# Reordering of the Winograd weight-combination steps (sum, high part, low part) and of neighbouring weight and low-rank work on the Scalar and Vector engines, batches 0 to 2

A Trainium2 kernel in raw Bass, reviewed for correctness before it was run.

## The reference

~~~python
import numpy as np
import jax
import jax.numpy as jnp
def _softmax(x, axis=-1):
    return jax.nn.softmax(x, axis=axis)
def _gelu(x):
    return jax.nn.gelu(x, approximate=True)
def _silu(x):
    return jax.nn.silu(x)
def _sigmoid(x):
    return jax.nn.sigmoid(x)
def _layernorm(x, axis=-1, eps=1e-05):
    m = jnp.mean(x, axis=axis, keepdims=True)
    v = jnp.var(x, axis=axis, keepdims=True)
    return (x - m) / jnp.sqrt(v + eps)
def _scatter_add(tgt, idx, src, axis=0):
    return tgt.at[idx].add(src)
def _segment_sum(src, seg, n):
    return jax.ops.segment_sum(src, seg, n)
kernel_name = 'mk_cond_resid_d2_seqx_r4_1578d0'
def setup_inputs(seed: int=0):
    np.random.seed(seed)
    _w = jnp.asarray
    def _rec_inputs():
        import jax
        import jax.numpy as jnp
        _rk = jax.random.key(seed)
        x = 7.22e-05 + 1 * jax.random.normal(jax.random.fold_in(_rk, 1), (8, 256, 1024), jnp.float32)
        _lenS = 256 - jax.random.randint(jax.random.fold_in(_rk, 7), (8,), 0, max(1, 256 // 4) + 1, jnp.int32)
        _lenS2 = 256 - jax.random.randint(jax.random.fold_in(_rk, 8), (8,), 0, max(1, 256 // 4) + 1, jnp.int32)
        condB_coeff = 0.00219231 + 0.0100837 * jax.random.normal(jax.random.fold_in(_rk, 11), (8,), jnp.float32)
        itok_B_0_23 = jax.random.randint(jax.random.fold_in(_rk, 13), (8,), 0, 24, jnp.int32)
        _validS = jnp.arange(256)[None, :] < _lenS[:, None]
        _validS2 = jnp.arange(256)[None, :] < _lenS2[:, None]
        _causal = jnp.tril(jnp.ones((256, 256), dtype=bool))
        mask_Bx4096x4096_ik1 = jnp.where(jnp.ones((8, 1024, 1024), dtype=bool), 1, 0).astype(jnp.int32)
        return (x, condB_coeff, itok_B_0_23, mask_Bx4096x4096_ik1)
    x, condB_coeff, itok_B_0_23, mask_Bx4096x4096_ik1 = _rec_inputs()
    def _L0_cond_setup():
        import jax, jax.numpy as jnp
        import numpy as np
        B, S, D_IN, D_OUT = (4, 128, 1024, 1024)
        key = jax.random.key(seed)
        k1, k2, k3, k4, k5 = jax.random.split(key, 5)
        hidden_states = jax.random.normal(k1, (B, S, D_IN), dtype=jnp.float32)
        W = jax.random.normal(k2, (D_OUT, D_IN), dtype=jnp.float32) * 0.02
        b = jax.random.normal(k3, (D_OUT,), dtype=jnp.float32) * 0.02
        coeff = jax.random.normal(k4, (B,), dtype=jnp.float32) * 0.01
        mask = jax.random.randint(k5, (B, D_IN, D_OUT), 0, 2, dtype=jnp.int32)
        return {'hidden_states': hidden_states, 'W': W, 'b': b, 'coeff': coeff, 'mask': mask}
    _L0_cond_all = _L0_cond_setup()
    _L0_cond_in = {k: v for k, v in _L0_cond_all.items() if k in ('W', 'b')}
    del _L0_cond_all
    def _L1_cond_setup():
        import jax, jax.numpy as jnp
        import numpy as np
        R = 16
        ALPHA = 32
        SCALING = ALPHA / R
        SLOTS = 32
        IN_F = 1024
        OUT_F = 1024
        B, T = (8, 256)
        key = jax.random.key(seed)
        k1, k2, k3, k4, k5, k6 = jax.random.split(key, 6)
        x = jax.random.normal(k1, (B, T, IN_F), dtype=jnp.float32)
        adapter_mapping = jax.random.randint(k2, (B,), 0, SLOTS, dtype=jnp.int32)
        W = jax.random.normal(k3, (OUT_F, IN_F), dtype=jnp.float32) * 0.02
        b = jax.random.normal(k4, (OUT_F,), dtype=jnp.float32) * 0.02
        lora_As = jax.random.normal(k5, (SLOTS, IN_F, R), dtype=jnp.float32) * 0.02
        lora_Bs = jax.random.normal(k6, (SLOTS, R, OUT_F), dtype=jnp.float32) * 0.02
        return {'x': x, 'adapter_mapping': adapter_mapping, 'W': W, 'b': b, 'lora_As': lora_As, 'lora_Bs': lora_Bs}
    _L1_cond_all = _L1_cond_setup()
    _L1_cond_in = {k: v for k, v in _L1_cond_all.items() if k in ('W', 'b', 'lora_As', 'lora_Bs')}
    del _L1_cond_all
    return {'x': x, 'condB_coeff': condB_coeff, 'itok_B_0_23': itok_B_0_23, 'mask_Bx4096x4096_ik1': mask_Bx4096x4096_ik1, 'L0_cond_W': _L0_cond_in['W'], 'L0_cond_b': _L0_cond_in['b'], 'L1_cond_W': _L1_cond_in['W'], 'L1_cond_b': _L1_cond_in['b'], 'L1_cond_lora_As': _L1_cond_in['lora_As'], 'L1_cond_lora_Bs': _L1_cond_in['lora_Bs']}
def reference(x, condB_coeff, itok_B_0_23, mask_Bx4096x4096_ik1, L0_cond_W, L0_cond_b, L1_cond_W, L1_cond_b, L1_cond_lora_As, L1_cond_lora_Bs):
    import jax
    import jax.numpy as jnp
    def _L0_cond_ref(hidden_states, W, b, coeff, mask):
        import jax, jax.numpy as jnp
        import numpy as np
        B, S, D_IN, D_OUT = (4, 128, 1024, 1024)
        output = jnp.einsum('bsi,oi->bso', hidden_states, W) + b
        sign = (2 * mask - 1).astype(hidden_states.dtype)
        diff = jnp.einsum('bsi,bio->bso', hidden_states, sign)
        return output + diff * coeff[:, None, None]
    def _L1_cond_ref(x, adapter_mapping, W, b, lora_As, lora_Bs):
        import jax, jax.numpy as jnp
        import numpy as np
        R = 16
        ALPHA = 32
        SCALING = ALPHA / R
        SLOTS = 32
        IN_F = 1024
        OUT_F = 1024
        B, T = (8, 256)
        base_out = jnp.einsum('bti,oi->bto', x, W) + b
        A = lora_As[adapter_mapping]
        Bm = lora_Bs[adapter_mapping]
        lora_h = jnp.einsum('bti,bir->btr', x, A)
        lora_out = jnp.einsum('btr,bro->bto', lora_h, Bm)
        return base_out + lora_out * SCALING
    x = x + _L0_cond_ref(x, L0_cond_W, L0_cond_b, condB_coeff, mask_Bx4096x4096_ik1)
    x = x + _L1_cond_ref(x, itok_B_0_23, L1_cond_W, L1_cond_b, L1_cond_lora_As, L1_cond_lora_Bs)
    return x
_drawn_inputs = setup_inputs
def setup_inputs(seed=0):
    import zlib
    import numpy as np
    out = dict(_drawn_inputs(seed))
    spreads = {}
    factors = {'L0_cond_b': 3.411, 'L1_cond_b': 4.716}
    for name, (base, spread) in spreads.items():
        noise = np.random.default_rng([zlib.crc32(name.encode()), seed]).standard_normal(out[name].shape)
        drawn = base * np.exp(spread * noise) if base else spread * noise
        out[name] = jnp.asarray(drawn.astype(out[name].dtype))
    for name, factor in factors.items():
        out[name] = (out[name] * factor).astype(out[name].dtype)
    return out
~~~

## The kernel before

This version passed the check below.

Parts that the change does not touch are left out, as marked.

~~~python
from contextlib import ExitStack
import concourse.bass as bass
from concourse import mybir
ALU = mybir.AluOpType
ACT = mybir.ActivationFunctionType
F32 = mybir.dt.float32
F32R = mybir.dt.float32r
I32 = mybir.dt.int32
P = 128
BANK = 512
RING = 6
SCALING = 2.0
def cond_residual_two_layers(nc, x, cols, slot_ids, mask, w0, w1, b1, lora_a, lora_b, out):
    NB, XG, _, PAIR, T = x.shape
    KT = XG * PAIR
    D = KT * P
    SLOTS, _, _, R = lora_a.shape
    ST = T // P
    HALF = D // 2
    HT = KT // 2
    HALVED = 4
    FIRST = 2
    B_HI, B_ALL = 6 * R, 7 * R
    assert PAIR * T == BANK == HALF and PAIR == 2 and ST == 2 and XG == 4 and R == 16
    assert HT < RING < KT and FIRST == 2 and NB > FIRST + 1
    Y11, Y21, Y12, Y22 = range(4)
    S1, S4, V12, S3, S2 = 1, 2, 4, 5, 6
    Y_ORDER = (Y11, S3, V12, Y22, S1, S2, S4)
    W11, W12, W21, W22, T1, T2, T4 = range(7)
    T3 = W12
    T_SUMS = [(T1, k) for k in range(HT)] + [(T3, 0), (T2, 0), (T3, 1), (T2, 1), (T4, 0), (T4, 1)]
    T_ORDER = [(T1, 0), (T1, 1)] + [(t, c) for c in range(2) for t in (T2, T3, T4)]
    with ExitStack() as ctx:
        def sb(name, shape, dt):
            return ctx.enter_context(nc.sbuf_tensor(name, shape, dt))
        def sem(name):
            return ctx.enter_context(nc.semaphore(name))
        ident = sb("ident", [P, P], F32)
        cols_all = sb("cols_all", [P, NB + KT], F32)
        coeff_all, b0_cols = cols_all[:, 0:NB], cols_all[:, NB:NB + KT]
        coeff_two = sb("coeff_two", [P, NB], F32)
        coeff_neg = sb("coeff_neg", [P, NB], F32)
        ids = sb("ids", [1, NB], I32)
        a_raw = sb("a_raw", [P, KT + HT, R], F32)
        a_parts = sb("a_parts", [P, KT + HT, 2, R], F32R)
        h_stack = sb("h_stack", [P, T], F32R)
        b_tmp = sb("b_tmp", [P, HALF], F32R)
        w1_at = nc.sbuf_top - 2 * 7 * HT * HALF * 4
        w1_size = 7 * HT * HALF * 4
        w1_raw = [nc.alloc_sbuf_tensor_at(f"w1_raw{n}", [P, 7, HT, HALF], F32, offset=w1_at + n * w1_size) for n in range(2)]
        w1_two = [nc.alloc_sbuf_tensor_at(f"w1_two{n}", [P, 7, HT, HALF], F32R, offset=w1_at + n * w1_size) for n in range(2)]
        ring_at = w1_at - 2 * RING * D * 4
        ring_raw = nc.alloc_sbuf_tensor_at("ring_raw", [P, 2, RING, D], F32, offset=ring_at)
        ring = nc.alloc_sbuf_tensor_at("ring", [P, 2, RING, D], F32R, offset=ring_at)
        wc_hi, wc_lo = ring[:, 0], ring[:, 1]
        w0_at, sums, mask_at = ring_raw[:, 0], ring_raw[:, 1], ring_raw[:, 1].bitcast(I32)
        x_at = ring_at - KT * 2 * T * 4
        x_both = nc.alloc_sbuf_tensor_at("x_both", [P, XG, 2, PAIR, T], F32, offset=x_at)
        x_two = nc.alloc_sbuf_tensor_at("x_two", [P, XG, 2, PAIR, T], F32R, offset=x_at)
        x_raw = x_both[:, :, 1]
        y_at = x_at - 7 * HT * 2 * P * 4
        y_raw = nc.alloc_sbuf_tensor_at("y_raw", [P, 7, HT, 2, P], F32, offset=y_at)
        y_two = nc.alloc_sbuf_tensor_at("y_two", [P, 7, HT, 2, P], F32R, offset=y_at)
        b_at = y_at - D * 4
        b_raw = nc.alloc_sbuf_tensor_at("b_raw", [P, D], F32, offset=b_at)
        b_stack = nc.alloc_sbuf_tensor_at("b_stack", [P, D], F32R, offset=b_at)
        z_at = b_at - ST * D * 4
        z_rows = nc.alloc_sbuf_tensor_at("z_rows", [P, ST, D], F32, offset=z_at)
        b1_raw = nc.alloc_sbuf_tensor_at("b1_raw", [KT, P], F32, offset=z_at)
        b1_parts = nc.alloc_sbuf_tensor_at("b1_parts", [KT, 2, P], F32R, offset=z_at + P * 4)
        fill_ones = nc.alloc_sbuf_tensor_at("fill_ones", [P, T], F32, offset=z_at + BANK * 4)
        fill_zeros = nc.alloc_sbuf_tensor_at("fill_zeros", [P, D], F32, offset=z_at + D * 4)
        assert nc.sbuf_base <= z_at, (nc.sbuf_base, z_at)
        banks = [ctx.enter_context(nc.psum_tensor(f"bank{j}", [P, BANK], F32)) for j in range(8)]
        SETS = ((5, 6, 7, 0), (1, 2, 3, 4))
        cols_in = sem("cols_in")
        ids_in = sem("ids_in")
        b1_in = sem("b1_in")
        w0_first = [sem(f"w0_first{u}") for u in range(HALVED)]
        mask_first = [sem(f"mask_first{u}") for u in range(HALVED)]
        x_in = [sem(f"x_in{g}") for g in range(XG)]
        w0_in = [sem(f"w0_in{j}") for j in range(RING)]
        ring_in = [sem(f"ring_in{j}") for j in range(RING)]
        w1_in = [sem(f"w1_in{k}") for k in range(KT)]
        w22_in = [sem(f"w22_in{c}") for c in range(2)]
        w21_in = [sem(f"w21_in{c}") for c in range(2)]
        a_in = sem("a_in")
        b_in = sem("b_in")
        z_out = [sem(f"z_out{s}") for s in range(ST)]
        ident_zero = sem("ident_zero")
        ident_done = sem("ident_done")
        coeff_done = sem("coeff_done")
        fill_done = sem("fill_done")
        stacks_set = sem("stacks_set")
        w0_diag = sem("w0_diag")
        w1_diag = sem("w1_diag")
        t_diag = sem("t_diag")
        b1_hi_done = sem("b1_hi_done")
        b1_lo_done = sem("b1_lo_done")
        b1_done = sem("b1_done")
        a_diff_done = sem("a_diff_done")
        a_hi_done = sem("a_hi_done")
        a_lo_done = sem("a_lo_done")
        b_hi_done = sem("b_hi_done")
        b_tmp_done = sem("b_tmp_done")
        b_lo_done = sem("b_lo_done")
        w1_hi_done = sem("w1_hi_done")
        w1_lo_done = sem("w1_lo_done")
        w12_copied = sem("w12_copied")
        t_sum_done = sem("t_sum_done")
        t_hi_done = sem("t_hi_done")
        t_lo_done = sem("t_lo_done")
        x_hi_done = sem("x_hi_done")
        x_lo_done = sem("x_lo_done")
        sum_done = sem("sum_done")
        wc_hi_done = sem("wc_hi_done")
        wc_lo_done = sem("wc_lo_done")
        block_used = sem("block_used")
        y_full = sem("y_full")
        y_copied = sem("y_copied")
        y_sum_done = sem("y_sum_done")
        s_done = sem("s_done")
        y_hi_done = sem("y_hi_done")
        y_lo_done = sem("y_lo_done")
        h_full = sem("h_full")
        h_hi_done = sem("h_hi_done")
        h_lo_done = sem("h_lo_done")
# ... lines 128 to 194 left out
        def t_count(t, c):
            return T_ORDER.index((t, c)) + 1
        def t_raw(t):
            return w1_raw[0][:, T4] if t == T3 else w1_raw[1][:, t]
        def z_rows_of(b, i):
            return ((1, 1), (1, 0), (0, 0), (0, 1))[i] if winograd(b) else (i // 2, i % 2)
# ... lines 201 to 210 left out
        X, V, W, Y = range(4)
        block = ctx.enter_context(nc.Block())
        @block.sync
        def _(sp):
# ... lines 215 to 260 left out
            for b in range(1, NB):
# ... lines 262 to 269 left out
                if b < FIRST:
                    for c in range(2):
                        load_quarter(T2, c, 1, w22_in[c])
                for u in range(RING, KT):
                    load_weights(b, u)
                if b < FIRST:
                    load_lora(b)
                    for c in range(2):
                        load_quarter(T4, c, 0, w21_in[c])
        @block.gpsimd
        def _(pool):
# ... lines 281 to 358 left out
        def _(pe):
# ... lines 360 to 509 left out
            def layer1_winograd(b):
                def whole(i, q, j, start):
                    pe.wait_ge(y_lo_done, y_parts(b, q))
                    if j in (T1, T2, T3, T4):
                        pe.wait_ge(t_lo_done, t_count(j, 1))
                    for k in range(HT):
# ... lines 516 to 519 left out
                whole(X, Y11, W11, True).then_inc(p_full, 1)
                whole(V, S3, T3, True).then_inc(p_full, 1)
                whole(W, V12, W21, True)
                pe.wait_ge(p_copied, copied + 2)
                whole(V, Y22, T4, False)
                pe.wait_ge(y_lo_done, y_parts(b, S1))
                pe.wait_ge(y_sum_done, KT * (b - 1) + HT + 1)
                winograd_low_rank(b)
                whole(Y, S1, T1, True).then_inc(p_full, 1)
                pe.wait_ge(p_copied, copied + 1)
                whole(X, S2, T2, False).then_inc(p_full, 1)
                close(b, W)
                close(b, V)
# ... lines 533 to 555 left out
        def _(act):
            def weights_high(b, k):
                e = entry(b, k)
                for lo, hi in ((0, HALF), (HALF, D)) if b == 0 and k < HALVED else ((0, D),):
# ... lines 560 to 568 left out
            def w12_copy(k):
                act.wait_ge(w1_in[k], 16)
                act.activation(t_raw(T3)[:, k, :], w1_raw[1][:, W12, k, :], ACT.Copy).then_inc(w12_copied, 1)
            def t_high(t, c):
                act.wait_ge(t_sum_done, t_sums(t, PAIR * c + 1 if t == T1 else c))
                if t == T3:
                    act.wait_ge(w12_read, 1)
                elif t == T4:
                    act.wait_ge(t_lo_done, t_count(T3, c))
                ks = slice(PAIR * c, PAIR * (c + 1))
                act.activation(w1_two[0][:, t, ks, :], t_raw(t)[:, ks, :], ACT.Copy).then_inc(t_hi_done, 1)
# ... lines 580 to 585 left out
                act.activation(y_two[:, y_rows(o), o % HT, 0, :], by_rows(first_bank(o)), ACT.Identity,
                               bias=b0_cols[:, o:o + 1]).then_inc(y_hi_done, 1)
            def y_copy(b, o):
                act.wait_ge(y_full, y_count(b, o))
                act.activation(y_raw[:, y_rows(o), o % HT, 1, :], by_rows(layer0_bank(b, o)[:, T:2 * T]), ACT.Identity,
                               bias=b0_cols[:, o:o + 1]).then_inc(y_copied, 1)
            def y_high_pair(b, g):
                act.wait_ge(y_sum_done, KT * (b - 1) + PAIR * (g + 1))
                o = PAIR * g
                ks = slice(o % HT, o % HT + PAIR)
                act.activation(y_two[:, y_rows(o), ks, 0, :], y_raw[:, y_rows(o), ks, 1, :],
                               ACT.Copy).then_inc(y_hi_done, 1)
            def y_high(b, n):
                if n in (Y11, V12, Y22):
                    act.wait_ge(y_sum_done, KT * (b - 1) + (HT if n == Y11 else KT))
                else:
                    act.wait_ge(s_done, s_count(b, n))
                at = S4 if n == V12 else S2 if n == S3 else n
                act.activation(y_two[:, n, :, 0, :], y_raw[:, at, :, 1, :], ACT.Copy).then_inc(y_hi_done, 1)
            def h_high(b):
                act.wait_ge(h_full, b + 1)
                hs = h_bank(b)[:].rearrange("p (s n t) -> p n s t", s=ST, n=2)
                for lo, hi, n in ((0, 2 * R, 0), (2 * R, 4 * R, 1), (B_HI, B_ALL, 0)):
                    act.activation(by_rows(h_stack[lo:hi, :]), hs[0:hi - lo, n], ACT.Copy,
                                   scale=SCALING).then_inc(h_hi_done, 1)
            def p_copy(b, n):
                i, to = ((X, W), (V, X), (X, Y))[n]
                act.wait_ge(p_full, 4 * (b - FIRST) + (1, 2, 4)[n])
                s, _ = z_rows_of(b, to)
                act.wait_ge(z_out[s], 16 * b)
                act.activation(z_piece(b, to), layer1_bank(b, i)[:], ACT.Copy).then_inc(p_copied, 1)
            def z_copy(b, i):
                act.wait_ge(z_full, 4 * b + z_place(b, i))
                s, _ = z_rows_of(b, i)
                need(act, z_out[s], 16 * b)
                act.activation(z_piece(b, i), layer1_bank(b, i)[:], ACT.Copy).then_inc(z_done, 1)
            def store(b, s, lo=0, hi=D):
                for i in range(4):
                    rows, n = z_rows_of(b, i)
                    if rows == s and lo <= n * HALF < hi:
                        z_read(act, b, i)
                act.dma_start(out_v[b, s][:, lo:hi], z_rows[:, s, lo:hi]).then_inc(z_out[s], 16)
            def lora_a_high(b):
                act.wait_ge(a_diff_done, b + 1)
                need(act, h_full, b)
                act.activation(a_parts[:, :, 0, :], a_raw[:], ACT.Copy).then_inc(a_hi_done, 1)
            def lora_b_high(b):
                act.wait_ge(b_in, 16 * (b + 1))
                act.activation(b_stack[0:B_HI, :], b_raw[0:B_HI, :], ACT.Copy).then_inc(b_hi_done, 1)
            def lora_b_copy(b, n):
                need(act, b_lo_done, 2 * b + n)
                act.activation(b_tmp[B_HI:B_ALL, :], b_raw[B_HI:B_ALL, n * HALF:(n + 1) * HALF],
                               ACT.Copy).then_inc(b_tmp_done, 1)
            act.dma_start(cols_all[:], cols).then_inc(cols_in, 16)
            g = pair(0, 0)
            act.dma_start(x_raw[:, g], x[0, g]).then_inc(x_in[g], 16)
            act.wait_ge(fill_done, 2)
            act.activation(h_stack[B_HI:P, :], fill_ones[B_HI:P, :], ACT.Copy).then_inc(stacks_set, 1)
            act.activation(b_stack[B_HI:P, :], fill_zeros[B_HI:P, :], ACT.Copy).then_inc(stacks_set, 1)
            x_high(0, 0)
            act.wait_ge(coeff_done, 2)
            weights_high(0, 0)
            x_high(0, 1)
            act.dma_start(ids[:], slot_ids).then_inc(ids_in, 16)
            act.dma_start(b1_raw[:], b1).then_inc(b1_in, 16)
            weights_high(0, 1)
            for u in range(2, HT):
                x_high(0, u)
                weights_high(0, u)
            act.wait_ge(cols_in, 16)
            w1_high(0)
            w12_copy(0)
            for o in range(HT):
                y_high_first(o)
            w1_high(1)
            w12_copy(1)
            w1_high(2)
            w12_copy(2)
            w1_high(3)
            w12_copy(3)
            for u in range(HT, KT):
                weights_high(0, u)
            lora_a_high(0)
            w1_high(HT)
            lora_b_high(0)
            for o in range(HT, KT):
                y_high_first(o)
            lora_b_copy(0, 0)
            for k in range(HT + 1, KT):
                w1_high(k)
            lora_b_copy(0, 1)
            weights_high(1, 0)
            x_high(1, 0)
            x_high(1, 1)
            weights_high(1, 1)
            x_high(1, 2)
            x_high(1, 3)
            h_high(0)
            weights_high(1, 2)
            weights_high(1, 3)
            for i in range(4):
                z_copy(0, i)
            for u in range(HT, KT - 1):
                weights_high(1, u)
            store(0, 0)
            store(0, 1)
            t_high(T1, 0)
            for o in range(HT - 1):
                y_copy(1, o)
            weights_high(1, KT - 1)
            y_copy(1, HT - 1)
            y_high_pair(1, 0)
            y_high_pair(1, 1)
            t_high(T1, 1)
            lora_b_high(1)
            lora_b_copy(1, 0)
            lora_a_high(1)
            for o in range(HT, KT):
                y_copy(1, o)
            y_high_pair(1, 2)
            y_high_pair(1, 3)
            lora_b_copy(1, 1)
            t_high(T2, 0)
            for u in range(3):
                weights_high(2, u)
            h_high(1)
            weights_high(2, 3)
            for g in range(XG):
                x_high(2, g)
            t_high(T3, 0)
            z_copy(1, 0)
            weights_high(2, 4)
            z_copy(1, 1)
            t_high(T4, 0)
            weights_high(2, 5)
            z_copy(1, 2)
            t_high(T2, 1)
            t_high(T3, 1)
            z_copy(1, 3)
            weights_high(2, KT - 2)
            store(1, 0)
            store(1, 1)
            y_copy(2, 0)
            y_copy(2, 1)
            weights_high(2, KT - 1)
            y_copy(2, 2)
            y_copy(2, 3)
            y_high(2, Y11)
            y_high(2, S3)
            t_high(T4, 1)
            lora_a_high(2)
            for o in range(HT, KT):
                y_copy(2, o)
            y_high(2, V12)
            y_high(2, Y22)
            lora_b_high(2)
            lora_b_copy(2, 0)
            p_copy(2, 0)
            y_high(2, S1)
            p_copy(2, 1)
            y_high(2, S2)
            y_high(2, S4)
            lora_b_copy(2, 1)
            def next_high(b):
                if b + 1 < NB:
                    weights_high(b + 1, 0)
                    weights_high(b + 1, 1)
                    x_high(b + 1, 0)
                    x_high(b + 1, 1)
                h_high(b)
                if b + 1 < NB:
                    weights_high(b + 1, PAIR)
                    x_high(b + 1, 2)
                    x_high(b + 1, 3)
                p_copy(b, 2)
                if b + 1 < NB:
                    weights_high(b + 1, HT - 1)
                    weights_high(b + 1, HT)
                    weights_high(b + 1, HT + 1)
            next_high(FIRST)
            for b in range(FIRST + 1, NB):
                weights_high(b, KT - 2)
                store(b - 1, 0)
                store(b - 1, 1)
                for o in range(HT):
                    y_copy(b, o)
                weights_high(b, KT - 1)
                y_high(b, Y11)
                y_high(b, S3)
                lora_b_high(b)
                lora_b_copy(b, 0)
                lora_a_high(b)
                for o in range(HT, KT):
                    y_copy(b, o)
                y_high(b, V12)
                y_high(b, Y22)
                lora_b_copy(b, 1)
                p_copy(b, 0)
                y_high(b, S1)
                p_copy(b, 1)
                y_high(b, S2)
                y_high(b, S4)
                next_high(b)
            store(NB - 1, 0, 0, HALF)
            store(NB - 1, 1)
            store(NB - 1, 0, HALF, D)
            for s in range(ST):
                act.wait_ge(z_out[s], 16 * (NB + 1 - s))
        @block.vector
        def _(dve):
            def weights_sum(b, k, h=None):
                e = entry(b, k)
                lo, hi = (0, D) if h is None else (HALF * h, HALF * (h + 1))
                if h == 0:
                    dve.wait_ge(mask_first[k], 16)
                else:
                    mask_landed(dve, e)
                if has_diagonal(b, k):
                    dve.wait_ge(w0_diag, diagonals(b, k) if h is None else diagonals(b, k, h))
                elif h == 0:
                    dve.wait_ge(w0_first[k], 16)
                else:
                    w0_landed(dve, e)
                dve.scalar_tensor_tensor(out=sums[:, e % RING, lo:hi], in0=mask_at[:, e % RING, lo:hi],
                                         scalar=coeff_two[:, b:b + 1], in1=w0_at[:, e % RING, lo:hi],
                                         op0=ALU.mult, op1=ALU.add).then_inc(sum_done, 1)
            def weights_low(b, k, h=None):
                lo, hi = (0, D) if h is None else (HALF * h, HALF * (h + 1))
                n = parts(b, k) if h is None else parts(b, k, h)
                dve.wait_ge(wc_hi_done, n)
                dve.wait_ge(sum_done, n)
                e = entry(b, k)
                dve.scalar_tensor_tensor(out=wc_lo[:, e % RING, lo:hi], in0=sums[:, e % RING, lo:hi],
                                         scalar=coeff_neg[:, b:b + 1], in1=wc_hi[:, e % RING, lo:hi].bitcast(F32),
                                         op0=ALU.add, op1=ALU.subtract).then_inc(wc_lo_done, 1)
            def step(b, k):
                if k < KT - 1:
                    weights_sum(b, k + 1)
                weights_low(b, k)
            def w1_low(k):
                dve.wait_ge(w1_hi_done, k + 1)
                if k < HT:
                    dve.wait_ge(t_sum_done, t_sums(T1, k))
                    dve.wait_ge(w12_copied, k + 1)
                j = PAIR * (k // HT)
# ... lines 831 to 833 left out
            def w22_diagonal(c):
                dve.wait_ge(w22_in[c], 16)
                for k in range(PAIR * c, PAIR * (c + 1)):
                    blk = t_raw(T2)[:, k, k * P:(k + 1) * P]
                    ins = dve.tensor_tensor(blk, blk, ident[:], ALU.add)
                ins.then_inc(t_diag, 1)
            def t1_sum(k):
                dve.wait_ge(w1_in[k], 16)
                dve.wait_ge(w1_diag, k + 1)
                dve.tensor_tensor(t_raw(T1)[:, k, :], w1_raw[1][:, W12, k, :], w1_raw[1][:, W11, k, :],
                                  ALU.subtract).then_inc(t_sum_done, 1)
            def t_sum(t, c):
                ks = slice(PAIR * c, PAIR * (c + 1))
                if t == T3:
                    dve.wait_ge(t_diag, c + 1)
                    dve.wait_ge(w12_copied, PAIR * (c + 1))
                    p, q = t_raw(T2), t_raw(T3)
                elif t == T2:
                    dve.wait_ge(t_sum_done, t_sums(T3, c))
                    p, q = t_raw(T2), t_raw(T1)
                else:
                    dve.wait_ge(w21_in[c], 16)
                    dve.wait_ge(t_sum_done, t_sums(T2, c))
                    p, q = t_raw(T4), t_raw(T2)
                dve.tensor_tensor(t_raw(t)[:, ks, :], p[:, ks, :], q[:, ks, :], ALU.subtract).then_inc(t_sum_done, 1)
            def t_low(t, c):
                ks = slice(PAIR * c, PAIR * (c + 1))
                dve.wait_ge(t_hi_done, t_count(t, c))
# ... lines 862 to 873 left out
                dve.wait_ge(y_copied, KT * (b - 1) + o + 1)
                ys = y_raw[:, y_rows(o), o % HT, 1, :]
                dve.tensor_tensor(ys, by_rows(layer0_bank(b, o)[:, 0:T]), ys, ALU.add).then_inc(y_sum_done, 1)
            def y_low_pair(b, g):
                dve.wait_ge(y_hi_done, y_parts(b, PAIR * g))
                o = PAIR * g
                ks = slice(o % HT, o % HT + PAIR)
                dve.tensor_tensor(y_two[:, y_rows(o), ks, 1, :], y_raw[:, y_rows(o), ks, 1, :],
                                  y_two[:, y_rows(o), ks, 0, :].bitcast(F32), ALU.subtract).then_inc(y_lo_done, 1)
            def y_add(b, n):
                def at(q):
                    return y_raw[:, q, :, 1, :]
                if n == S3:
                    dve.wait_ge(y_sum_done, KT * (b - 1) + HT)
                    to, p, q, op = S2, Y11, Y21, ALU.subtract
                elif n == S1:
                    dve.wait_ge(y_sum_done, KT * (b - 1) + KT)
                    to, p, q, op = S1, Y21, Y22, ALU.add
                elif n == S2:
                    dve.wait_ge(y_sum_done, KT * (b - 1) + KT)
                    dve.wait_ge(y_lo_done, y_parts(b, S3))
                    to, p, q, op = S2, Y22, S2, ALU.subtract
                else:
                    dve.wait_ge(s_done, s_count(b, S2))
                    dve.wait_ge(y_lo_done, y_parts(b, V12))
                    to, p, q, op = S4, Y12, S2, ALU.subtract
                dve.tensor_tensor(at(to), at(p), at(q), op).then_inc(s_done, 1)
            def y_low(b, n):
                dve.wait_ge(y_hi_done, y_parts(b, n))
                at = S4 if n == V12 else S2 if n == S3 else n
                dve.tensor_tensor(y_two[:, n, :, 1, :], y_raw[:, at, :, 1, :],
                                  y_two[:, n, :, 0, :].bitcast(F32), ALU.subtract).then_inc(y_lo_done, 1)
            def h_low(b):
                dve.wait_ge(h_hi_done, 3 * (b + 1))
                hs = h_bank(b)[:].rearrange("p (s n t) -> p n s t", s=ST, n=2)
                dve.scalar_tensor_tensor(out=by_rows(h_stack[4 * R:6 * R, :]), in0=hs[0:2 * R, 0], scalar=SCALING,
                                         in1=by_rows(h_stack[0:2 * R, :]).bitcast(F32),
                                         op0=ALU.mult, op1=ALU.subtract).then_inc(h_lo_done, 1)
            def p_add(b):
                dve.wait_ge(p_full, 4 * (b - FIRST) + 3)
                dve.wait_ge(p_copied, 3 * (b - FIRST) + 2)
                to = z_piece(b, X)
                dve.tensor_tensor(to, layer1_bank(b, Y)[:], to, ALU.add).then_inc(p_added, 1)
            def z_add(b, i):
                dve.wait_ge(z_full, 4 * b + z_place(b, i))
                if i == X:
                    dve.wait_ge(p_added, b - FIRST + 1)
                else:
                    dve.wait_ge(p_copied, 3 * (b - FIRST) + (1 if i == W else 3))
                if i == V:
                    dve.wait_ge(z_out[1], 16 * b)
                of = z_piece(b, Y if i == V else i)
                dve.tensor_tensor(z_piece(b, i), layer1_bank(b, i)[:], of, ALU.add).then_inc(z_added, 1)
            dve.memset(fill_ones[B_HI:P, :], 1.0).then_inc(fill_done, 1)
            dve.memset(fill_zeros[B_HI:P, :], 0.0).then_inc(fill_done, 1)
            dve.wait_ge(coeff_done, 2)
            weights_sum(0, 0, 0)
            x_low(0, 0)
            weights_sum(0, 0, 1)
            weights_low(0, 0, 0)
            for u in range(1, HT):
                weights_low(0, u - 1, 1)
                weights_sum(0, u, 0)
                x_low(0, u)
                weights_sum(0, u, 1)
                weights_low(0, u, 0)
            weights_low(0, HT - 1, 1)
            dve.wait_ge(cols_in, 16)
            t1_sum(0)
            y_low_first(0)
            w1_low(0)
            y_low_first(1)
            t1_sum(1)
            w1_low(1)
            y_low_first(2)
            y_low_first(3)
            t1_sum(2)
            w1_low(2)
            weights_sum(0, HT)
            for u in range(HT, KT):
                step(0, u)
            t1_sum(HT - 1)
            w1_low(HT - 1)
            y_low_first(HT)
            w1_low(HT)
            y_low_first(HT + 1)
            w1_low(HT + 1)
            y_low_first(HT + 2)
            y_low_first(HT + 3)
            weights_sum(1, 0)
            w1_low(HT + 2)
            weights_sum(1, 1)
            w1_low(HT + 3)
            x_low(1, 0)
            weights_low(1, 0)
            x_low(1, 1)
            h_low(0)
            weights_low(1, 1)
            weights_sum(1, 2)
            x_low(1, 2)
            x_low(1, 3)
            weights_sum(1, 3)
            weights_low(1, 2)
            step(1, 3)
            step(1, 4)
            step(1, 5)
            weights_low(1, 6)
            weights_sum(1, 7)
            y_sum(1, 0)
            y_sum(1, 1)
            weights_low(1, 7)
            y_sum(1, 2)
            y_sum(1, 3)
            y_low_pair(1, 0)
            y_low_pair(1, 1)
            w22_diagonal(0)
            t_sum(T3, 0)
            t_sum(T2, 0)
            t_low(T1, 0)
            for o in range(HT, KT):
                y_sum(1, o)
            w22_diagonal(1)
            t_sum(T3, 1)
            y_low_pair(1, 2)
            y_low_pair(1, 3)
            weights_sum(2, 0)
            t_sum(T2, 1)
            weights_sum(2, 1)
            weights_low(2, 0)
            weights_sum(2, 2)
            weights_low(2, 1)
            weights_low(2, 2)
            h_low(1)
            weights_sum(2, 3)
            t_sum(T4, 0)
            for g in range(XG):
                x_low(2, g)
            weights_low(2, 3)
            t_low(T1, 1)
            t_sum(T4, 1)
            t_low(T2, 0)
            weights_sum(2, 4)
            t_low(T3, 0)
            weights_low(2, 4)
            weights_sum(2, 5)
            t_low(T4, 0)
            weights_low(2, 5)
            weights_sum(2, KT - 2)
            t_low(T2, 1)
            weights_low(2, KT - 2)
            weights_sum(2, KT - 1)
            for o in range(HT):
                y_sum(2, o)
            y_add(2, S3)
            weights_low(2, KT - 1)
            t_low(T3, 1)
            y_low(2, Y11)
            y_low(2, S3)
            for o in range(HT, KT):
                y_sum(2, o)
            y_add(2, S1)
            t_low(T4, 1)
            y_low(2, V12)
            y_add(2, S2)
            y_low(2, Y22)
            y_low(2, S1)
            y_add(2, S4)
            y_low(2, S2)
            y_low(2, S4)
            def next_low(b):
                if b + 1 < NB:
                    weights_sum(b + 1, 0)
                    step(b + 1, 0)
                    weights_low(b + 1, 1)
                    x_low(b + 1, 0)
                    weights_sum(b + 1, PAIR)
                    x_low(b + 1, 1)
                h_low(b)
                p_add(b)
                if b + 1 < NB:
                    weights_sum(b + 1, HT - 1)
                    weights_low(b + 1, PAIR)
                    x_low(b + 1, 2)
                    x_low(b + 1, 3)
                    weights_low(b + 1, HT - 1)
                    weights_sum(b + 1, HT)
                    weights_sum(b + 1, HT + 1)
                z_add(b, W)
                if b + 1 < NB:
                    weights_low(b + 1, HT)
                z_add(b, V)
                if b + 1 < NB:
                    weights_low(b + 1, HT + 1)
                z_add(b, X)
                z_add(b, Y)
            next_low(FIRST)
            for b in range(FIRST + 1, NB):
                weights_sum(b, KT - 2)
                weights_low(b, KT - 2)
                for o in range(HT):
                    y_sum(b, o)
                weights_sum(b, KT - 1)
                y_add(b, S3)
                weights_low(b, KT - 1)
                y_low(b, Y11)
                y_low(b, S3)
                for o in range(HT, KT):
                    y_sum(b, o)
                y_add(b, S1)
                y_low(b, V12)
                y_add(b, S2)
                y_low(b, Y22)
                y_low(b, S1)
                y_add(b, S4)
                y_low(b, S2)
                y_low(b, S4)
                next_low(b)
def kernel(x, condB_coeff, itok_B_0_23, mask_Bx4096x4096_ik1, L0_cond_W, L0_cond_b, L1_cond_W, L1_cond_b,
           L1_cond_lora_As, L1_cond_lora_Bs):
    import numpy as np
    import concourse.bacc as bacc
    from concourse.bass_utils import run_bass_kernel_spmd
    nc = bacc.Bacc("TRN2", target_bir_lowering=False, num_devices=1, dynamic_dma_scratch_size=1024)
    x, w0, w1, la = (np.asarray(a) for a in (x, L0_cond_W, L1_cond_W, L1_cond_lora_As))
    NB, T, D = x.shape
    KT = D // P
    given = {"x": x.reshape(NB, T, KT // 2, 2, P).transpose(0, 2, 4, 3, 1),
             "cols": np.concatenate([np.broadcast_to(np.asarray(condB_coeff), (P, NB)),
                                     np.asarray(L0_cond_b).reshape(KT, P).T], axis=1),
             "slot_ids": np.asarray(itok_B_0_23).reshape(1, NB), "mask": mask_Bx4096x4096_ik1,
             "w0": w0.T.reshape(KT, P, D), "w1": w1.T.reshape(KT, P, D), "b1": np.asarray(L1_cond_b).reshape(KT, P),
             "lora_a": la.reshape(la.shape[0], KT, P, la.shape[2]).transpose(0, 2, 1, 3), "lora_b": np.tile(np.asarray(L1_cond_lora_Bs), (1, 7, 1))}
    arrays, args = {}, []
    for name, a in given.items():
        a = np.ascontiguousarray(a)
        arrays[f"in_{name}"] = a
        args.append(nc.dram_tensor(f"in_{name}", a.shape, mybir.dt.from_np(a.dtype), kind="ExternalInput").ap())
    args.append(nc.dram_tensor("out", (NB, T, D), F32, kind="ExternalOutput").ap())
    cond_residual_two_layers(nc, *args)
    result = run_bass_kernel_spmd(nc, [arrays], core_ids=[0])
    return result.results[0]["out"]
~~~

## The change

From batch 2 on, layer 1 uses a seven-product Winograd scheme whose combined weights T1 to T4 are prepared during batches 0 and 1 and early batch 2. The change makes `T_ORDER` T1, T3, T4, T2, which is closer to the order in which the tensor engine consumes them, so T2, whose product is issued last, is split last. The Scalar and Vector streams are rearranged to match: `t_low(T1, 1)` and `weights_sum(2, 0)` move into an earlier gap, `h_high`/`h_low` run sooner, and the batch 1 result copies are grouped. The aim is less stalling around the move from batch 1 to batch 2.

~~~diff
--- before.py
+++ after.py
@@ -28,9 +28,9 @@
     Y_ORDER = (Y11, S3, V12, Y22, S1, S2, S4)
     W11, W12, W21, W22, T1, T2, T4 = range(7)
     T3 = W12
     T_SUMS = [(T1, k) for k in range(HT)] + [(T3, 0), (T2, 0), (T3, 1), (T2, 1), (T4, 0), (T4, 1)]
-    T_ORDER = [(T1, 0), (T1, 1)] + [(t, c) for c in range(2) for t in (T2, T3, T4)]
+    T_ORDER = [(t, c) for t in (T1, T3, T4, T2) for c in range(2)]
     with ExitStack() as ctx:
         def sb(name, shape, dt):
             return ctx.enter_context(nc.sbuf_tensor(name, shape, dt))
         def sem(name):
@@ -677,11 +677,11 @@
             weights_high(1, 0)
             x_high(1, 0)
             x_high(1, 1)
             weights_high(1, 1)
+            h_high(0)
             x_high(1, 2)
             x_high(1, 3)
-            h_high(0)
             weights_high(1, 2)
             weights_high(1, 3)
             for i in range(4):
                 z_copy(0, i)
@@ -704,25 +704,24 @@
                 y_copy(1, o)
             y_high_pair(1, 2)
             y_high_pair(1, 3)
             lora_b_copy(1, 1)
-            t_high(T2, 0)
-            for u in range(3):
-                weights_high(2, u)
+            weights_high(2, 0)
+            weights_high(2, 1)
             h_high(1)
+            weights_high(2, 2)
             weights_high(2, 3)
             for g in range(XG):
                 x_high(2, g)
             t_high(T3, 0)
             z_copy(1, 0)
+            t_high(T3, 1)
+            for i in range(1, 4):
+                z_copy(1, i)
             weights_high(2, 4)
-            z_copy(1, 1)
             t_high(T4, 0)
             weights_high(2, 5)
-            z_copy(1, 2)
-            t_high(T2, 1)
-            t_high(T3, 1)
-            z_copy(1, 3)
+            t_high(T4, 1)
             weights_high(2, KT - 2)
             store(1, 0)
             store(1, 1)
             y_copy(2, 0)
@@ -731,9 +730,10 @@
             y_copy(2, 2)
             y_copy(2, 3)
             y_high(2, Y11)
             y_high(2, S3)
-            t_high(T4, 1)
+            t_high(T2, 0)
+            t_high(T2, 1)
             lora_a_high(2)
             for o in range(HT, KT):
                 y_copy(2, o)
             y_high(2, V12)
@@ -965,10 +965,10 @@
             weights_sum(1, 1)
             w1_low(HT + 3)
             x_low(1, 0)
             weights_low(1, 0)
+            h_low(0)
             x_low(1, 1)
-            h_low(0)
             weights_low(1, 1)
             weights_sum(1, 2)
             x_low(1, 2)
             x_low(1, 3)
@@ -989,52 +989,52 @@
             w22_diagonal(0)
             t_sum(T3, 0)
             t_sum(T2, 0)
             t_low(T1, 0)
+            t_low(T1, 1)
+            weights_sum(2, 0)
             for o in range(HT, KT):
                 y_sum(1, o)
             w22_diagonal(1)
             t_sum(T3, 1)
             y_low_pair(1, 2)
             y_low_pair(1, 3)
-            weights_sum(2, 0)
-            t_sum(T2, 1)
             weights_sum(2, 1)
             weights_low(2, 0)
             weights_sum(2, 2)
             weights_low(2, 1)
-            weights_low(2, 2)
             h_low(1)
             weights_sum(2, 3)
-            t_sum(T4, 0)
+            weights_low(2, 2)
+            t_sum(T2, 1)
             for g in range(XG):
                 x_low(2, g)
             weights_low(2, 3)
-            t_low(T1, 1)
+            t_sum(T4, 0)
+            weights_sum(2, 4)
             t_sum(T4, 1)
-            t_low(T2, 0)
-            weights_sum(2, 4)
+            weights_low(2, 4)
             t_low(T3, 0)
-            weights_low(2, 4)
             weights_sum(2, 5)
+            t_low(T3, 1)
+            weights_low(2, 5)
             t_low(T4, 0)
-            weights_low(2, 5)
             weights_sum(2, KT - 2)
-            t_low(T2, 1)
+            t_low(T4, 1)
             weights_low(2, KT - 2)
             weights_sum(2, KT - 1)
             for o in range(HT):
                 y_sum(2, o)
+            weights_low(2, KT - 1)
             y_add(2, S3)
-            weights_low(2, KT - 1)
-            t_low(T3, 1)
+            t_low(T2, 0)
             y_low(2, Y11)
             y_low(2, S3)
             for o in range(HT, KT):
                 y_sum(2, o)
             y_add(2, S1)
-            t_low(T4, 1)
             y_low(2, V12)
+            t_low(T2, 1)
             y_add(2, S2)
             y_low(2, Y22)
             y_low(2, S1)
             y_add(2, S4)
~~~

## The check

The check is the build for the chip, then a run in the instruction-level simulator with its race detector on. The run must end, and the outputs must be finite and agree with the reference within bounds. The ways it can end:

A. it passes
B. a data race: two accesses to the same memory (SBUF, PSUM or DRAM) that nothing orders, a PSUM bank conflict among them
C. a semaphore race: a wait that different increments can meet, or an increment or clear that is not ordered with a wait and can change what the wait sees
D. deadlock or hang: instructions wait on each other for ever, whether the build finds the cycle, the simulator stops, or the run times out
E. NaN or inf turns up in an output or on the way
F. wrong values: finite, but they differ from the reference by more than the check allows
G. a read of memory that was never written or still holds another tile's data, or an access out of bounds
H. the build refuses the kernel: no space, an operand or instruction that the hardware rules do not allow, or a check of the builder such as low-precision accumulation
I. the chip stops the program with an error

## The review, before the run

**Counts of the split (safe).** `T_ORDER` now gives T1 = 1, 2; T3 = 3, 4; T4 = 5, 6; T2 = 7, 8. Scalar calls `t_high` in exactly that order, and Vector calls `t_low` in the same order. PE waits become 4 for T3, 6 for T4, 2 for T1 and 8 for T2, and all are reachable. `T_SUMS` is unchanged. Vector still issues the sums as T1 ×4, (T3,0), (T2,0), (T3,1), (T2,1), (T4,0), (T4,1), so counts 5 to 10 still name the right instructions.

**T3 and T4 sharing a slot (safe).** T3 raw lives in `w1_raw[0][:, T4]`, where T4's high part goes. `act.wait_ge(t_lo_done, t_count(T3, c))` is now 3 and 4. `t_low(T3, c)` precedes the need on Vector, with no cycle. T3's high part still waits on `w12_read`.

**T2 raw (safe).** `t_sum(T4, c)` reads `t_raw(T2)`. Both T4 sums precede `t_low(T2, 0)` and `t_low(T2, 1)`.

**T1 raw (not safe).** `t_raw(T1)` is `w1_raw[1][:, T1]`. The low parts go to `w1_two[1]`, allocated at the same offset `w1_at + n * w1_size`. The body of `t_low` is omitted, but the high part goes to `w1_two[0][:, t, ks, :]`, so the low part belongs in `w1_two[1][:, t, ks, :]`. `t_low(T1, c)` therefore replaces T1 by its rounding remainder in place.

`t_sum(T2, c)` still needs the unsplit T1: `p, q = t_raw(T2), t_raw(T1)`.
- Old order for c = 1: `t_sum(T2, 1)`, then much later `t_low(T1, 1)`.
- New order: `t_low(T1, 0)`, `t_low(T1, 1)`, `weights_sum(2, 0)`, …, `t_sum(T3, 1)`, …, `weights_low(2, 2)`, `t_sum(T2, 1)`.

Half c = 0 is still right. For c = 1, k-blocks 2 and 3, T2 becomes W22 − lo(T1) ≈ W22 instead of W22 − W12 + W11. `t_sum(T4, 1)` then inherits the error.

The missing term W12 − W11 has off-diagonal spread of about 0.028, and should hold about −1 on the diagonal because W11 carries the residual identity. Contracting 256 rows of S2 against it gives errors of order one. They enter through `whole(X, S2, T2, False)` in batches 2 to 7. Everything stays finite.

**Would the race detector speak first?** The write by `t_low(T1, 1)` and the later read are both on Vector. The Trainium skill's VectorE page says a same-engine read-after-write needs a semaphore. Here `t_sum(T2, 1)` waits for `t_sum_done` ≥ 7. That count comes from `t_sum(T3, 1)`, issued after `t_low(T1, 1)` on the in-order queue. The accesses look ordered, only in the wrong order.

**Deadlock.**
- If the omitted lines of `t_low` wait on T2's sum for T1, Vector would wait on its own later instruction. About two lines seem to remain there, which leaves little room for a conditional wait.
- `weights_sum(2, 0)` now precedes `y_sum(1, 4..7)` and needs Pool's `w0_diag`. If Pool finishes `b_lo` for (1,1) first, it depends on `lora_b_copy(1, 1)`. Scalar issues that after `y_high_pair(1, 3)`, which needs those same `y_sum`s: a cycle. Pool's order is not shown.
- `h_high(0)` and `h_high(1)` move ahead of work that their PE inputs should not need.
- All four `z_copy(1, i)` now precede `weights_high(2, 4)`, as batch 0 already does with its own.

**Other hazards.** No new tensor, PSUM bank, shape or dtype appears. The ring slot for (2,0) is still guarded by its load waits. No uninitialised read is added.

**Least trusted place:** `t_low(T1, 1)` ahead of `t_sum(T2, 1)`.

Chances: A 3%, B 8%, C 1%, D 20%, E 1%, F 65%, G 1%, H 1%, I 0%.

Forecast: F.

## The result

The version read memory that it had not written, or went out of bounds.

~~~text
RuntimeError: Attempt to read data for sbuf tensor w1_raw1_50 (id: 16) accessed memory that's potentially conflicting with
  - w1_two1_52 (line 51, 
~~~

## The repair

A later version passed the same check. Against the failing version:

~~~diff
--- before.py
+++ after.py
@@ -984,34 +984,34 @@
             weights_low(1, 7)
             y_sum(1, 2)
             y_sum(1, 3)
             y_low_pair(1, 0)
             y_low_pair(1, 1)
             w22_diagonal(0)
             t_sum(T3, 0)
             t_sum(T2, 0)
             t_low(T1, 0)
-            t_low(T1, 1)
-            weights_sum(2, 0)
+            w22_diagonal(1)
+            t_sum(T3, 1)
             for o in range(HT, KT):
                 y_sum(1, o)
-            w22_diagonal(1)
-            t_sum(T3, 1)
+            weights_sum(2, 0)
             y_low_pair(1, 2)
             y_low_pair(1, 3)
             weights_sum(2, 1)
             weights_low(2, 0)
             weights_sum(2, 2)
             weights_low(2, 1)
             h_low(1)
+            t_sum(T2, 1)
             weights_sum(2, 3)
             weights_low(2, 2)
-            t_sum(T2, 1)
+            t_low(T1, 1)
             for g in range(XG):
                 x_low(2, g)
             weights_low(2, 3)
             t_sum(T4, 0)
             weights_sum(2, 4)
             t_sum(T4, 1)
             weights_low(2, 4)
             t_low(T3, 0)
             weights_sum(2, 5)
@@ -1020,21 +1020,21 @@
             t_low(T4, 0)
             weights_sum(2, KT - 2)
             t_low(T4, 1)
             weights_low(2, KT - 2)
             weights_sum(2, KT - 1)
             for o in range(HT):
                 y_sum(2, o)
             weights_low(2, KT - 1)
             y_add(2, S3)
-            t_low(T2, 0)
             y_low(2, Y11)
             y_low(2, S3)
+            t_low(T2, 0)
             for o in range(HT, KT):
                 y_sum(2, o)
             y_add(2, S1)
             y_low(2, V12)
             t_low(T2, 1)
             y_add(2, S2)
             y_low(2, Y22)
             y_low(2, S1)
             y_add(2, S4)
~~~

## Which parts matter

Each of these was run through the same check:

- only the part of the repair at lines 993 to 998 (from `t_low(T1, 1)`) of the failing version: read memory that it had not written, or went out of bounds ("RuntimeError: Attempt to read data for sbuf tensor w1_two1_52 (id: 18) accessed memory that's potentially conflicting with /   - w1_raw1_50 (line 50, ")
- only the part of the repair at lines 1006 to 1008 (from `weights_sum(2, 3)`) of the failing version: read memory that it had not written, or went out of bounds, as before
- only the part of the repair at lines 1029 to 1032 (from `t_low(T2, 0)`) of the failing version: read memory that it had not written, or went out of bounds, as before
- the repair without its part at lines 993 to 998 (from `t_low(T1, 1)`) of the failing version: read memory that it had not written, or went out of bounds, as before
- the repair without its part at lines 1006 to 1008 (from `weights_sum(2, 3)`) of the failing version: read memory that it had not written, or went out of bounds ("RuntimeError: Attempt to read data for sbuf tensor w1_two1_52 (id: 18) accessed memory that's potentially conflicting with /   - w1_raw1_50 (line 50, ")
- the repair without its part at lines 1029 to 1032 (from `t_low(T2, 0)`) of the failing version: passed the check

## Why

**The fault.** `t_low(T1, 1)` now stands on the Vector engine ahead of `t_sum(T2, 1)`, which still needs the unsplit T1.

- `t1_sum(k)` writes T1 through `t_raw(T1)`, which is `w1_raw[1][:, T1]`.
- `w1_raw` and `w1_two` are both allocated at `offset=w1_at + n * w1_size`, so `w1_raw[1]` and `w1_two[1]` name the same bytes.
- `t_high` puts the high part in `w1_two[0]`. The body of `t_low` is left out in part, but the counterpart place for the low part is `w1_two[1][:, t, ks, :]`, over the raw sum.
- For T2, `t_sum` takes `p, q = t_raw(T2), t_raw(T1)` and reads `q[:, ks, :]`. For c = 1, `ks` is slice(2, 4).

**Order of events.** The failing stream runs `t_sum(T2, 0)`, `t_low(T1, 0)`, `t_low(T1, 1)`, and only after `weights_low(2, 2)` comes `t_sum(T2, 1)`. Half 0 is summed before it is split. Half 1 is split first, so k-blocks 2 and 3 of T1 were last written through `w1_two1`. The read through `w1_raw1` is then refused, which fits the two tensor names in the message. In the old order `t_sum(T2, 1)` came before `t_low(T1, 1)`.

The message does not name the instruction. Of the moved steps, this is the only one found that reads `w1_raw[1]` after its low part was written: both T4 sums, which read `t_raw(T2)`, still precede both `t_low(T2, c)`.

**The repair.** The cure is one move in two parts. The part from `t_low(T1, 1)` (lines 993 to 998) takes the early call away. The part from `weights_sum(2, 3)` (lines 1006 to 1008) pulls `t_sum(T2, 1)` up and puts `t_low(T1, 1)` after it.

The runs agree:
- With only the second part, or the repair without the first, the early split remains and the run fails as before.
- With only the first part, or the repair without the second, no `t_low(T1, 1)` is left. The message then reverses: `w1_two1` is read where `w1_raw1` still owns the bytes. By the code this fits the tensor engine reading the low part of T1 half 1. Its T1 wait of 2 on `t_lo_done` can be met by other splits, so the wait does not stop it.
- With both parts and not the third, the check passes.

This is a true cure: T2 is formed from T1 again, and T1 is still the first in `T_ORDER` to be split.

**Not involved.** The part from `t_low(T2, 0)` (lines 1029 to 1032) is not needed. The new `T_ORDER`, the Scalar stream and the earlier `h_high` and `h_low` stay as they were in the failing version.

**Not settled.** The first part also moves `w22_diagonal(1)`, `t_sum(T3, 1)` and `weights_sum(2, 0)`, and the second moves `t_sum(T2, 1)` earlier. No run separates these from the move of `t_low(T1, 1)`. By the code, moving that call alone to just after `t_sum(T2, 1)` should be enough (not run).

## On a chip

By the code, it would also do harm on a chip: `t_sum(T2, 1)` would subtract the rounding remainder of T1 instead of T1, so half of T2, and half of T4 through `t_sum(T4, 1)`, would be wrong but finite in batches 2 to 7. The refusal of the read is the simulator's; no page or code shown gives the chip such a check, and the version was not run on one.

## The review in hindsight

The review named the cause exactly, down to the pair of calls and the shared offset, and chose F where the result is G. The step that decided the cause was comparing the old and new place of `t_low(T1, 1)` against the operands of `t_sum(T2, 1)`.

The wrong step is giving G 1% on the strength of "No uninitialised read is added", which holds for bytes that were never written but does not cover the rest of case G. It asked whether the race detector would speak before the comparison, but not whether the read itself would be refused. Case G also covers memory that "still holds another tile's data". The review had already written that `w1_two[1]` is a second tensor "allocated at the same offset", and the read goes through the first. That was enough to expect G ahead of any comparison of values.

Its first two deadlock suspicions do not fit the run. If the refused read is `t_sum(T2, 1)`, the in-order Vector stream had already passed `t_low(T1, 1)`, `weights_sum(2, 0)` and the `y_sum(1, o)` calls.

## What to carry to other kernels

When a split or conversion works in place, list every reader of the unsplit value, and check after each reordering that all of them still come before it, half by half: here half 0 kept its order and half 1 lost it. Correct semaphore counts and a true order between two instructions do not help when the order is the wrong way round. Where two tensors alias the same bytes, a read through one after a write through the other can be refused by this simulator before any value is compared, as the messages here show in both directions. A moved call must also be moved whole: dropping `t_low(T1, 1)` without putting it back gave the mirror-image refusal.
